# A change to a kernel

A Trainium2 kernel in raw Bass. Each change is traced through the code before it is run; then its result is given, and at the end why.

## The inputs

From the reference program:

~~~python
kernel_name = 'mk_prb_d4_jaxref_r8_e42a52'
~~~

The reference program's inputs, by name, type and shape:

~~~text
L0_attn_x: float32 [4, 512, 256]
L0_attn_A: float32 [256, 64]
L0_attn_B: float32 [256, 64]
L0_attn_C_w: float32 [256, 256]
L0_attn_C_b: float32 [256]
L0_attn_D_w: float32 [256, 256]
L0_attn_D_b: float32 [256]
L0_attn_log_delta: float32 [256]
L0_ffn_in_gamma: float32 [256]
L0_ffn_in_beta: float32 [256]
L0_ffn_agg_w: float32 [256, 256]
L0_ffn_agg_b: float32 [256]
L0_ffn_pn_gamma: float32 [256]
L0_ffn_pn_beta: float32 [256]
L0_ffn_d1_w: float32 [256, 1024]
L0_ffn_d1_b: float32 [1024]
L0_ffn_d2_w: float32 [1024, 256]
L0_ffn_d2_b: float32 [256]
L0_ffn_bc_w: float32 [256, 256]
L0_ffn_bc_b: float32 [256]
L0_ffn_gate_w: float32 [256, 256]
L0_ffn_gate_b: float32 [256]
L0_ffn_out_gamma: float32 [256]
L0_ffn_out_beta: float32 [256]
L1_ffn_gate_w: float32 [32, 256]
L1_ffn_gate_b: float32 [32]
L1_ffn_w_gate: float32 [32, 256, 128]
L1_ffn_b_gate: float32 [32, 128]
L1_ffn_w_up: float32 [32, 256, 128]
L1_ffn_b_up: float32 [32, 128]
L1_ffn_w_down: float32 [32, 128, 256]
L1_ffn_b_down: float32 [32, 256]
L2_attn_Wq: float32 [256, 1024]
L2_attn_Wk: float32 [256, 1024]
L2_attn_Wv: float32 [256, 2048]
L2_attn_Wg: float32 [256, 2048]
L2_attn_Ws: float32 [256, 1024]
L2_attn_Wo: float32 [2048, 256]
L2_attn_g_norm_weight: float32 [128]
L2_ffn_ln1_w: float32 [256]
L2_ffn_ln2_w: float32 [256]
L2_ffn_kv_d_w: float32 [256, 64]
L2_ffn_q_d_w: float32 [256, 64]
L2_ffn_k_u_w: float32 [64, 128]
L2_ffn_v_u_w: float32 [64, 256]
L2_ffn_q_u_w: float32 [64, 128]
L2_ffn_rope_k_w: float32 [256, 128]
L2_ffn_rope_q_w: float32 [64, 128]
L2_ffn_o_w: float32 [256, 256]
L2_ffn_sh_gate: float32 [256, 128]
L2_ffn_sh_up: float32 [256, 128]
L2_ffn_sh_down: float32 [128, 256]
L2_ffn_r_gate: float32 [7, 256, 128]
L2_ffn_r_up: float32 [7, 256, 128]
L2_ffn_r_down: float32 [7, 128, 256]
L2_ffn_router_w: float32 [256, 7]
L2_ffn_router_b: float32 [7]
L3_attn_qkv: float32 [256, 768]
L3_attn_o_proj: float32 [256, 256]
L3_attn_gamma: float32 [256]
L3_attn_beta: float32 [256]
L3_ffn_gate_w: float32 [256, 8]
L3_ffn_w0: float32 [8, 256, 512]
L3_ffn_w1: float32 [8, 256, 512]
L3_ffn_wo: float32 [8, 512, 256]
L3_ffn_decoder_segment_ids: int32 [4, 256]
L3_ffn_decoder_positions: int32 [4, 256]
~~~

## The kernel

This version passes the check below. Parts that the changes do not touch are left out, as marked.

~~~python
from contextlib import ExitStack
import numpy as np
import concourse.bass as bass
from concourse import mybir
F32 = mybir.dt.float32
ALU = mybir.AluOpType
ACT = mybir.ActivationFunctionType
AX = mybir.AxisListType
P = 128
ROW = 260
B, T, D = 4, 512, 256
TOK = B * T
TILES = TOK // P
DC = D // P
GROUPS = TILES // 2
TB = T // P
NEG = -1e30
C_ID, C_TRI, C_NEG, C_BLK, C_EVEN, C_HALF, C_ONE, C_COUNT = 0, 128, 256, 384, 512, 514, 530, 531
# ... lines 19 to 21 left out
C_BLOCKS = C_LEVELS + TILES
# ... lines 23 to 28 left out
    def __init__(self, eng, sem, base=0, total=None):
        self.eng, self.sem, self.base, self.total, self.n = eng, sem, base, total, 0
# ... lines 31 to 39 left out
class Stage:
    def __init__(self, nc, keep, scope, name):
        self.nc, self.keep, self.scope, self.name = nc, keep, scope, name
# ... lines 43 to 46 left out
    def sb(self, name, shape):
        return self.scope.enter_context(self.nc.sbuf_tensor(f"{self.name}_{name}", shape, F32))
# ... lines 49 to 52 left out
    def ps(self, name, shape):
        return self.scope.enter_context(self.nc.psum_tensor(f"{self.name}_{name}", shape, F32))
# ... lines 55 to 61 left out
        ins = pe.matmul(out, a, b, start=start and k == 0, stop=stop and k == 2, **kw)
# ... lines 63 to 77 left out
def col_group(t, g, p):
    return t[:].rearrange("d c (g q p) -> d c g q p", q=P, p=2)[:, :, g, :, p]
# ... lines 80 to 98 left out
    do(eng.scalar_tensor_tensor(out=var[:], in0=raw[:, :, 2], scalar=4.0 / D, in1=var[:],
                                op0=ALU.mult, op1=ALU.add))
    do(eng.scalar_tensor_tensor(out=var[:], in0=raw[:, :, 5], scalar=4.0 / D, in1=var[:],
                                op0=ALU.mult, op1=ALU.add))
# ... lines 103 to 107 left out
class Normalise:
    BANKS = 4
    def __init__(self, st, core, src, tok_out, out_T, eps, rms=False, gain=None, shift=None, also_load=None, ring=4,
                 turned=None, parts=2, row=None, banks=None):
        self.core, self.src, self.tok_out, self.out_T, self.eps, self.rms = core, src, tok_out, out_T, eps, rms
# ... lines 113 to 121 left out
            self.turned = st.ps("turned", [P, self.BANKS, 512]) if turned is None else turned
# ... lines 123 to 130 left out
        self.do = None
    def row_of(self, t):
        return self.tok_out[:, t, :] if self.tok_out is not None else self.row[t % self.ring]
    def bank(self, t):
# ... lines 135 to 143 left out
    def part_stats(self, dve, part):
        raw, tiles = self.raw, slice(part * self.PER, (part + 1) * self.PER)
        if self.do is None:
            self.do = Steps(dve, self.dve_step)
        do = self.do
# ... lines 149 to 160 left out
        do(dve.scalar_tensor_tensor(out=x, in0=raw[:, tiles, 2], scalar=4.0 / D, in1=x, op0=ALU.mult, op1=ALU.add))
        do(dve.scalar_tensor_tensor(out=x, in0=raw[:, tiles, 5], scalar=4.0 / D, in1=x, op0=ALU.mult, op1=ALU.add))
# ... lines 163 to 166 left out
    def tile_row(self, dve, t):
# ... lines 168 to 176 left out
        else:
            dve.tensor_scalar(self.row_of(t), self.src[:, t, :], self.mean[:, t:t + 1], self.rstd[:, t:t + 1],
                              ALU.subtract, ALU.mult).then_inc(self.rows_ready, 1)
# ... lines 180 to 187 left out
    def part_power(self, pool, part):
        tiles = slice(part * self.PER, (part + 1) * self.PER)
# ... lines 190 to 195 left out
    def tile_turn(self, pe, t):
# ... lines 197 to 199 left out
        for c in range(DC):
            ins = pe.transpose(self.bank(t)[:, c * P:(c + 1) * P], self.row_of(t)[:, c * P:(c + 1) * P], self.core.ident)
        ins.then_inc(self.rows_turned, 1)
    def tensor(self, pe, behind=None):
        for t in range(TILES):
            self.tile_turn(pe, t)
            if behind is not None and t >= 2:
                pe.wait_ge(self.rows_taken, t - 1)
                behind(t - 2)
        if behind is not None:
            for t in range(TILES - 2, TILES):
                pe.wait_ge(self.rows_taken, t + 1)
                behind(t)
    def tile_out(self, act, t):
        act.wait_ge(self.rows_turned, t + 1)
        out, turned = col_group(self.out_T, t // 2, t % 2), self.bank(t)[:, 0:D]
        if not self.n_gain:
            act.activation(out, turned.rearrange("p (c q) -> p c q", c=DC), ACT.Copy).then_inc(self.rows_taken, 1)
            return
        for c in range(DC):
            if self.shift is not None:
                ins = act.activation(out[:, c, :], turned[:, c * P:(c + 1) * P], ACT.Identity,
                                     bias=self.gs[:, 1, c:c + 1], scale=self.gs[:, 0, c:c + 1])
# ... lines 223 to 234 stand in the diff
        Normalise.__init__(self, st, core, src, tok_out, None, eps, also_load=w.load_first)
        self.dst, self.w, self.hi_out = dst, w, st.sem("hi_out")
    def vector(self, dve):
        for part in range(self.parts):
            self.part_stats(dve, part)
        for t in range(TILES + self.BEHIND):
            if t < TILES:
                self.tile_row(dve, t)
            if t >= self.BEHIND:
                n = t - self.BEHIND
                dve.wait_ge(self.hi_out, n + 1)
                lo, hi = (col_group(x, n // 2, n % 2) for x in (self.dst.lo, self.dst.hi))
                dve.tensor_tensor(lo, self.bank(n)[:, 0:D].rearrange("p (c q) -> p c q", c=DC), hi.bitcast(F32),
                                  ALU.subtract).then_inc(self.rows_taken, 1)
    def gpsimd(self, pool):
# ... lines 250 to 252 left out
        pool.tensor_tensor(w.parts.lo[:, 0, :], w.raw[:, 0, :], w.parts.hi[:, 0, :].bitcast(F32), ALU.subtract
                           ).then_inc(w.split, B)
    def scalar(self, act):
        w = self.w
        for t in range(TILES):
            if t == self.AT:
                act.wait_ge(w.arrived[0], 96)
                act.activation(w.parts.hi[:, 0, :], w.raw[:, 0, :], ACT.Copy).then_inc(w.hi_ready, B)
            act.wait_ge(self.rows_turned, t + 1)
            act.activation(col_group(self.dst.hi, t // 2, t % 2),
                           self.bank(t)[:, 0:D].rearrange("p (c q) -> p c q", c=DC), ACT.Copy).then_inc(self.hi_out, 1)
# ... lines 264 to 303 left out
def layer0_mix(nc, st, core, w, gsT, gateT, last_rows, also_store):
    sem = st.sem
    HC = w.HIDDEN // P
# ... lines 307 to 316 left out
    turned, hidden_turned, to_all, out_rows = pS[:, 0:DC * B], pS[:, 8:8 + HC * B], pS[:, 48:48 + DC * B], pS[0:B, 256:512]
# ... lines 318 to 326 left out
    with nc.Block() as block:
# ... lines 328 to 332 left out
        def _(pe):
            def project(n):
                m, kind = n // 3, n % 3
                b, o = m // DC, m % DC
                here = core.xnT[:, :, b * T:(b + 1) * T]
                if kind == 0:
                    out, weight, ready = pD[:, m % 2, :], w.d, s["d_ready"]
                    if m >= 2:
                        pe.wait_ge(s["sig_ready"], m - 1)
                elif kind == 1:
                    out, weight, ready = pC[:, m % 2, :], w.c, s["c_ready"]
                    if m >= 2:
                        pe.wait_ge(s["sig_used"], m - 1)
                else:
                    out, weight, ready = pG[:], w.g, s["g_ready"]
                    if m >= 1:
                        pe.wait_ge(s["gate_ready"], m)
                for c in range(DC):
                    ins = pe.matmul(out, weight[:, c, o * P:(o + 1) * P], here[:, c, :], start=(c == 0),
                                    stop=(c == DC - 1))
                ins.then_inc(ready, 1)
# ... lines 354 to 362 left out
            done = 0
# ... lines 364 to 372 left out
            for b in range(KS):
# ... lines 374 to 387 left out
                for half in range(2):
                    pe.wait_ge(s["h_biased"], 2 * b + half + 1)
                    for h in range(HC // 2):
                        at = B * (half * (HC // 2) + h)
# ... lines 392 to 412 left out
        def _(act):
# ... lines 414 to 429 left out
            done = 0
# ... lines 431 to 519 left out
def layer0_join(nc, st, core, w, gsT, gateT):
    sem = st.sem
    y, gain = core.xn, w.out_norm[:, 0, :]
    SLOTS, HALF = 4, TILES // 2
# ... lines 524 to 527 left out
    sums, ff = st.ps("sums", [P, SLOTS, 512]), st.ps("ff", [P, SLOTS, 512])
    names = "diag_ready sums_back ff_back rows_copied x_added y_ready stats dve_step var_ready rstd_ready gained added".split()
    s = {n: sem(n) for n in names}
    with nc.Block() as block:
        @block.scalar
        def _(act):
# ... lines 534 to 540 left out
            for t in range(TILES):
# ... lines 542 to 544 left out
                act.activation(row[:, t % SLOTS, :], sums[:, t % SLOTS, 0:D], ACT.Copy).then_inc(s["rows_copied"], 1)
# ... lines 546 to 559 left out
        def _(pool):
            for half in range(2):
                tiles = slice(half * HALF, (half + 1) * HALF)
# ... lines 563 to 570 left out
        def _(dve):
            do = Steps(dve, s["dve_step"])
            for half in range(2):
                tiles = slice(half * HALF, (half + 1) * HALF)
# ... lines 575 to 580 left out
                dve.wait_ge(s["y_ready"], (half + 1) * HALF)
                dve.bn_stats(raw[:, tiles.stop - 1, :], y[:, tiles.stop - 1, :]).then_inc(s["stats"], 1)
                dve.wait_ge(s["stats"], (half + 1) * HALF)
# ... lines 584 to 593 left out
            def add(t):
                dve.wait_ge(s["gained"], t + 1)
                dve.wait_ge(s["rstd_ready"], t // HALF + 1)
# ... lines 597 to 599 left out
            for t in range(TILES):
                dve.scalar_tensor_tensor(out=y[:, t, :], in0=y[:, t, :], scalar=mean[:, t:t + 1], in1=gain,
                                         op0=ALU.subtract, op1=ALU.mult).then_inc(s["gained"], 1)
# ... lines 603 to 605 left out
class Attention1:
    HD, H2, PAD = 16, 8, 32
    def __init__(self, st, core, slots, bank4):
        HD, H2, PAD = self.HD, self.H2, self.PAD
        self.core, self.slots = core, slots
        self.keys, self.e = st.sb("keys", [P, 2, DC, P]), st.sb("e", [P, 2, H2, P])
        self.vals, self.sums = st.sb("vals", [P, 2, H2, PAD]), st.sb("sums", [P, 2, DC, P])
        self.inv, self.part = st.sb("inv", [P, 2, H2]), st.sb("part", [P, 2, H2, HD])
        self.ps = bank4[:].rearrange("q j (p c k) -> q j p c k", p=2, c=DC)
        self.po = st.ps("out", [P, 2, 2, DC, P])
        (self.ones, self.keys_ready, self.vals_ready, self.scores_ready, self.exp_ready, self.masked, self.summed,
         self.sums_copied, self.out_ready, self.inv_ready, self.scaled, self.tile_done) = (st.sem(n) for n in (
             "ones keys_ready vals_ready scores_ready exp_ready masked summed sums_copied out_ready inv_ready scaled "
             "tile_done").split())
# ... lines 620 to 623 left out
    def gpsimd(self, pool):
        pool.memset(self.vals[:], 1.0).then_inc(self.ones, 1)
    def tensor(self, pe):
        heads = [(c, j) for c in range(DC) for j in range(4)]
        def scores(g, p, first=False):
            pe.wait_ge(self.keys_ready, 2 * g + p + 1)
            if not first:
                pe.wait_ge(self.exp_ready, 2 * g + p)
            for c, j in heads:
                rows = self.keys[32 * j:32 * j + 32, p, c, :]
                ins = pe.matmul(self.ps[:, j, p, c, :], rows, rows, start=True, stop=True)
            ins.then_inc(self.scores_ready, 1)
        def values(g, p):
# ... lines 637 to 642 stand in the diff
            ins.then_inc(self.summed, 1)
        def back(g, p):
            pe.wait_ge(self.sums_copied, 2 * g + p + 3)
            pe.wait_ge(self.tile_done, 2 * g + p + 1)
            for c in range(DC):
                ins = pe.transpose(self.po[:, p, 1, c, :], self.sums[:, p, c, :], self.core.ident)
            ins.then_inc(self.out_ready, 1)
        pe.sem_inc(self.summed, 2)
        pe.sem_inc(self.out_ready, 2)
        scores(0, 0, first=True)
        scores(0, 1)
        values(0, 0)
        with pe.Fori(0, GROUPS - 1) as g:
            scores(g + 1, 0)
            values(g, 1)
            back(g, 0)
            scores(g + 1, 1)
            values(g + 1, 0)
            back(g, 1)
        values(GROUPS - 1, 1)
        back(GROUPS - 1, 0)
        back(GROUPS - 1, 1)
    def scalar(self, act):
        core, HD = self.core, self.HD
        def key_rows(g, p):
            act.activation(self.keys[:, p, :, :], col_group(core.xnT, g, p), ACT.Copy,
                           scale=core.consts[:, C_EVEN + p:C_EVEN + p + 1]).then_inc(self.keys_ready, 1)
        def value_rows(g, p):
            act.wait_ge(self.summed, 2 * g + p + 1)
            act.activation(self.vals[:, p, :, 0:HD],
                           self.own(core.xn[:, bass.ds(2 * g + p, 1), :].rearrange("q t d -> q (t d)"), p),
                           ACT.Copy).then_inc(self.vals_ready, 1)
        def weights(g, p):
            act.wait_ge(self.scores_ready, 2 * g + p + 1)
            act.activation(self.e[:, p, :, :].rearrange("q (c j) k -> q j c k", c=DC), self.ps[:, :, p, :, :], ACT.Exp,
                           scale=HD ** -0.5).then_inc(self.exp_ready, 1)
        def copy_sums(g, p):
            act.wait_ge(self.summed, 2 * g + p + 3)
            act.wait_ge(self.out_ready, 2 * g + p + 1)
            act.activation(self.sums[:, p], self.po[:, p, 0], ACT.Copy).then_inc(self.sums_copied, 1)
        act.sem_inc(self.sums_copied, 2)
        key_rows(0, 0)
        key_rows(0, 1)
        act.wait_ge(self.ones, 1)
        value_rows(0, 0)
        weights(0, 0)
        value_rows(0, 1)
        with act.Fori(0, GROUPS - 1) as g:
            key_rows(g + 1, 0)
            weights(g, 1)
            copy_sums(g, 0)
            value_rows(g + 1, 0)
            key_rows(g + 1, 1)
            weights(g + 1, 0)
            copy_sums(g, 1)
            value_rows(g + 1, 1)
        weights(GROUPS - 1, 1)
        copy_sums(GROUPS - 1, 0)
        copy_sums(GROUPS - 1, 1)
    def vector(self, dve):
        core, HD, H2 = self.core, self.HD, self.H2
        def mask(g, p):
            dve.wait_ge(self.exp_ready, 2 * g + p + 1)
            dve.tensor_tensor(self.e[:, p, :, :], self.e[:, p, :, :], core.blk.unsqueeze(1).to_broadcast([P, H2, P]),
                              ALU.mult).then_inc(self.masked, 1)
        def finish(g, p):
            n = 2 * g + p
            dve.wait_ge(self.out_ready, n + 3)
            o = self.po[:, p, 1].rearrange("q c (j d) -> q (c j) d", d=self.PAD)
            dve.reciprocal(self.inv[:, p, :], o[:, :, HD]).then_inc(self.inv_ready, 1)
            dve.wait_ge(self.inv_ready, n + 1)
            dve.tensor_tensor(self.part[:, p, :, :], o[:, :, 0:HD],
                              self.inv[:, p, :].unsqueeze(2).to_broadcast([P, H2, HD]), ALU.mult
                              ).then_inc(self.scaled, 1)
            dve.wait_ge(self.scaled, n + 1)
            x = self.own(core.x[:, bass.ds(n, 1), :].rearrange("q t d -> q (t d)"), p)
            dve.tensor_tensor(x, x, self.part[:, p, :, :], ALU.add).then_inc(self.tile_done, 1)
# ... lines 720 to 731 stand in the diff
    WQ, WC = 3 * DC * P, 3 * DC * P + 2 * DC * 2 * P
    def __init__(self, st, dram, raw):
        self.dram, self.PV = dram, 2 * P
        self.raw, self.parts = raw, st.sb_parts("w", [P, 2, self.WC])
        self.o = st.sb("w_o", [P, 2, 2, D])
        self.arrived, self.hi_ready, self.split = [st.sem("w0_in"), st.sem("w1_in")], st.sem("w_hi"), st.sem("w_split")
    def qks(self, t, slot):
# ... lines 739 to 741 left out
    def load(self, sp, slot, hp):
        for k, n in enumerate(("Ws", "Wq", "Wk")):
# ... lines 744 to 746 left out
        for k, n in enumerate(("Wv", "Wg")):
# ... lines 748 to 755 left out
def layer2_abc(nc, st, core, dram, a, w, aT, w2):
# ... lines 757 to 759 left out
    PER = 2 * B
    ROUNDS = HP // 2
    ones = core.consts[:, C_ONE:C_ONE + 1].to_broadcast([P, T])
# ... lines 763 to 792 left out
    FILL = {n: k for k, n in enumerate("s q k v0 v1 g0 g1 kt et rt hv".split())}
# ... lines 794 to 796 left out
    def bank(name):
# ... lines 798 to 811 left out
    with nc.Block() as block:
# ... lines 813 to 852 left out
        def _(pe):
            pe.wait_ge(s["zeros"], 1)
            def ring_free(name, u):
                n = FILL[name]
                if n >= 3:
                    by = taken_by[n - 3]
                    per = per_unit.get(by, 1)
                    step = 1 if n - 3 in (FILL["v0"], FILL["g0"]) else per
# ... lines 861 to 878 left out
            def project_tokens(name, half, u, k):
# ... lines 880 to 882 left out
                for t in range(2):
                    at = b * T + (2 * half + t) * P
# ... lines 885 to 896 left out
            def scores(u, k):
# ... lines 898 to 989 left out
            def unit(u, k, first, last):
                kn = (k + 1) % PER
                def project(steps):
                    if not last:
                        part(steps, u + 1, kn)
# ... lines 995 to 1084 left out
        def _(dve):
# ... lines 1086 to 1107 left out
            def mask(ready, dst, done, u):
                dve.wait_ge(s[ready], u + 1)
                for h in range(2):
                    dve.tensor_tensor(dst[:, h], pst[:, h], tri8, ALU.mult).then_inc(s[done], 1)
# ... lines 1112 to 1201 left out
class Attention2Weights:
    def __init__(self, st, dram, row):
        LAT = 64
        at = 0
        def place(k, n):
# ... lines 1207 to 1224 left out
def layer2_attention(nc, st, core, dram, aT, w):
# ... lines 1226 to 1228 left out
    VW = HD + 1
# ... lines 1230 to 1234 left out
    nm, past = st.sb("nm", [P, 2, TB, P]), st.sb("past", [P, 4, 3])
    mask = st.scope.enter_context(nc.sbuf_tensor(st.name + "_mask", [P, 5, P], r32))
# ... lines 1237 to 1251 left out
    def place(key, *by):
# ... lines 1253 to 1265 left out
    for g in range(G + 2):
        for pair in range(2):
            behind = g - 2 if pair == 0 else g - 1
# ... lines 1269 to 1299 left out
    with nc.Block() as block:
# ... lines 1301 to 1307 left out
            def project(b):
                x = [aT[:, c, b * T:(b + 1) * T] for c in range(DC)]
                ps = free(("low", b))
                for c in range(DC):
                    ins = pe.matmul(ps[:, 0, :], w_kvq[:, c, :], x[c], start=(c == 0), stop=(c == DC - 1))
                ins.then_inc(s["low_ready"], 1)
                lo = low[:, b % 2]
                for o_ in range(DC):
                    cols = slice(o_ * P, (o_ + 1) * P)
                    k, q = free(("k", b, o_)), free(("q", b, o_))
                    for c in range(DC):
                        pe.matmul(k[:, 0, :], w_kr[:, c, cols], x[c], start=(c == 0), stop=False)
                    for c in range(DC):
                        pe.matmul(k[:, 1, :], w_kt[:, c, cols], x[c], start=(c == 0), stop=(c == DC - 1))
                    pe.wait_ge(s["low_copied"], b + 1)
                    pe.matmul(k[:, 0, :], w_low[0:LAT, 0, cols], lo[0:LAT, :], start=False, stop=True
                              ).then_inc(s["rot_ready"], 1)
                    pe.matmul(q[:, 0, :], w_low[LAT:P, 0, cols], lo[LAT:P, :], start=True, stop=True)
                    vp = free(("v", b)) if o_ == 0 else slot["v", b]
                    pe.matmul(q[:, 1, :], w_low[LAT:P, 1, cols], lo[LAT:P, :], start=True, stop=True
                              ).then_inc(s["rot_ready"], 1)
                    for t in range(2):
                        at = (2 * o_ + t) * P
                        ins = pe.matmul(vp[:, o_, t * D:(t + 1) * D], lo[0:LAT, at:at + P], w_low[0:LAT, 1, :],
                                        start=True, stop=True)
                ins.then_inc(s["v_ready"], 1)
# ... lines 1334 to 1499 left out
        def _(dve):
# ... lines 1501 to 1521 left out
            for g in range(G):
                p = g % 2
                spare = HD * (1 - p)
                top = nm[:, p, :, spare:P:32].rearrange("q b h -> q h b")
# ... lines 1526 to 1583 left out
    s.routed, s.experts, s.top, s.kind, s.weigh = 32, 32, 4, "swiglu", "softmax"
# ... lines 1585 to 1591 left out
    s.routed, s.experts, s.top, s.kind, s.weigh = 7, 8, 2, "silu", "sigmoid"
# ... lines 1593 to 1598 left out
    s.routed, s.experts, s.top, s.kind, s.weigh = 8, 8, 2, "silu", "softmax"
    s.factor = 1.0
    return s
def route(nc, st, core, spec, aT, cw, a, first_loads, first_hi, first_lo):
    sem = st.sem
    a_hi = sem("a_hi")
    R, K = spec.routed, spec.top
    E8 = max(R, 8)
    w, bias = st.sb("w", [P, DC, R]), st.sb("bias", [P, R])
    scores = st.sb("scores", [P, TILES, E8])
    top = st.sb("top", [P, TILES, 8])
    which = st.scope.enter_context(nc.sbuf_tensor(st.name + "_which", [P, TILES, 8], mybir.dt.uint32))
    weight, hit = st.sb("weight", [P, TILES, K]), st.sb("hit", [P, TILES, R])
    total = st.sb("total", [P, TILES])
    logits = st.ps("logits", [P, TILES, 32])
    w_in, products, step, act_done = sem("w_in"), sem("products"), sem("step"), sem("act_done")
    picked, at_score = sem("picked"), sem("at_score")
# ... lines 1616 to 1622 left out
    with nc.Block() as block:
# ... lines 1624 to 1671 left out
        def _(dve):
# ... lines 1673 to 1703 left out
            numbers = core.consts[:, C_COUNT:C_COUNT + R].unsqueeze(1).to_broadcast([P, TILES, R])
            if spec.experts > R:
                do(dve.memset(cw[:, :, R:spec.experts], spec.factor))
            for k in range(K):
                to = cw[:, :, 0:R] if k == 0 else hit[:]
# ... lines 1709 to 1723 left out
def experts(nc, st, core, spec, aT):
    sem = st.sem
    E = spec.experts
    I = spec.gate.shape[2]
    MC = I // P
# ... lines 1729 to 1732 left out
    PER = BLOCKS * MC
    STEPS = U * PER
    LAG = 3 if spec.kind == "swiglu" else 2
# ... lines 1736 to 1738 left out
    PIECES = WC // PIECE
# ... lines 1740 to 1784 left out
    py = st.ps("py", [P, 2, 4, D])
# ... lines 1786 to 1792 left out
    def piece_after(k):
        u, r = k // PER, k % PER
        first = LAG if U == 2 else 0
        step = 3 if PIECES > 1 else 1
# ... lines 1797 to 1805 left out
    with nc.Block() as block:
# ... lines 1807 to 1899 left out
        def _(dve):
# ... lines 1901 to 1940 left out
            behind = 1 if swiglu else 0
            def body(i, first, last):
                for k in range(STEPS + (LAG + 1 if last else 0)):
# ... lines 1944 to 1949 left out
                    done = k - LAG - 1
# ... lines 1951 to 1953 left out
class Slots:
    def __init__(self, nc, st, layer, spec):
        self.spec = spec
        self.E, self.K, self.I = spec.routed, spec.top, spec.gate.shape[2]
# ... lines 1958 to 1960 left out
        self.xs = nc.dram_tensor(layer + "_slots_in", [rows, ROW], F32).ap()
        self.ys = nc.dram_tensor(layer + "_pairs_out", [PAIR_ROWS + self.K * TOK, D], F32).ap()
        self.cleared, self.scattered, self.loaded = st.sem("cleared"), st.sem("scattered"), st.sem("loaded")
        self.router_in, self.ROUTER = st.sem("router_in"), 16 * (1 + (spec.router_bias is not None))
        self.CLEARS = 4
    def clear(self, sp, zeros):
        n = self.blocks // (2 * self.CLEARS)
        for k in range(self.CLEARS):
            to = self.xs[k * n * 2 * P:(k + 1) * n * 2 * P, :].rearrange("(n q i) d -> q n (i d)", q=P, i=2)
            sp.dma_start(to, zeros[:].unsqueeze(1).to_broadcast([P, n, 2 * ROW])).then_inc(self.cleared, 16)
# ... lines 1971 to 1979 left out
        self.router_b = st.sb("router_b", [P, self.E]) if self.spec.router_bias is not None else None
    def load_router(self, sp):
        sp.dma_start(self.router[:], in_chunks(self.spec.router)).then_inc(self.router_in, 16)
        if self.router_b is not None:
            sp.dma_start(self.router_b[:], on_all_partitions(self.spec.router_bias, P)).then_inc(self.router_in, 16)
# ... lines 1985 to 1997 left out
        do(dve.scalar_tensor_tensor(out=spare[:], in0=marks[:, :, 0], scalar=0.0,
                                    in1=core.consts[:, C_SLOT + blocks.start:C_SLOT + blocks.stop],
                                    op0=ALU.is_equal, op1=ALU.mult))
# ... lines 2001 to 2003 left out
class Slots1(Slots):
    def place(self, st):
        E, I = self.E, self.I
# ... lines 2007 to 2011 left out
    STRIPS = 4
# ... lines 2013 to 2024 left out
    def load_rest(self, sp):
        spec = self.spec
        for k, b in enumerate((spec.gate_b, spec.up_b)):
            sp.dma_start(self.bias[:, :, k, :], on_all_partitions(b, P)).then_inc(self.loaded, 16)
        for j in range(self.STRIPS):
            sp.dma_start(self.down_b[j * self.E:(j + 1) * self.E, :], spec.down_b).then_inc(self.loaded, 16)
class Slots3(Slots):
    def load_in_route(self, sp):
        pass
    def place(self, st):
# ... lines 2035 to 2039 left out
    def load(self, sp):
        self.load_router(sp)
        for to, src, chunks in ((self.gate, self.spec.gate, DC), (self.up, self.spec.up, DC),
                                (self.down, self.spec.down, self.MC)):
            for c in range(chunks):
                sp.dma_start(to[:].rearrange("p e (c n) -> p e c n", c=chunks)[:, :, c, :],
                             src[:, c * P:(c + 1) * P, :].rearrange("e p n -> p e n")).then_inc(self.loaded, 16)
def slots_route(nc, st, core, r, aT, norm, beside=None, then=None):
# ... lines 2048 to 2053 stand in the diff
        if then is None:
# ... lines 2055 to 2080 stand in the diff
        def _(sp):
            norm.sync(sp)
            r.load_in_route(sp)
            if beside is not None:
                beside.sync(sp)
            if then is not None:
                sp.wait_ge(s["scratch_free"], 1)
                then.sync(sp)
        @block.gpsimd
        def _(pool):
            pool.memset(ones[:], 1.0).then_inc(s["ones_ready"], 1)
            norm.gpsimd(pool)
            if beside is not None:
                beside.gpsimd(pool)
            if then is not None:
                then.gpsimd(pool)
                pool.wait_ge(r.cleared, 16 * r.CLEARS)
                for k in range(K):
                    pool.wait_ge(s["slots_ready"], k + 1)
                    r.scatter(pool, core, k * TILES, (k + 1) * TILES)
# ... lines 2101 to 2128 stand in the diff
            act.wait_ge(s["centred"], 1)
            act.activation(r.weight[:], r.weight[:], ACT.Exp).then_inc(s["act_done"], 1)
            if r.cw is not None:
                act.wait_ge(s["centred"], 2)
                act.activation(r.cw[:], r.cw[:], ACT.Exp).then_inc(s["act_done"], 1)
            if then is not None:
                then.scalar(act)
        @block.vector
        def _(dve):
# ... lines 2138 to 2191 stand in the diff
            do(dve.reduce_sum(total[:], r.weight[:], AX.X))
# ... lines 2193 to 2198 stand in the diff
                mid = slice(k * PART, (k + 1) * PART)
                numbers = core.consts[:, C_BLOCKS + k * PART:C_BLOCKS + (k + 1) * PART]
                do(dve.tensor_tensor(past, upto[:].unsqueeze(1).to_broadcast([P, PART, E]),
                                     numbers.unsqueeze(2).to_broadcast([P, PART, E]), ALU.is_le))
                do(dve.reduce_sum(owner[:, mid], past, AX.X))
            do(dve.tensor_scalar(owner[:], owner[:], float(E - 1), None, ALU.min))
            do(dve.tensor_copy(r.owner_of[:], owner[:]))
            do(dve.tensor_scalar(owner[:], owner[:], 1.0, None, ALU.add))
            if then is not None:
                dve.sem_inc(s["scratch_free"], 1)
                then.vector(dve)
def add_pairs(dve, core, r, landed, back_in, added):
    for g in range(GROUPS):
        dve.wait_ge(back_in[g], 32)
        for k in range(r.K):
            for t in (2 * g, 2 * g + 1):
                if k:
                    dve.wait_ge(added, 2 * r.K * g + 2 * (k - 1) + t % 2 + 1)
                dve.scalar_tensor_tensor(out=core.x[:, t, :], in0=landed[:, t, k, :], scalar=r.weight[:, t, k:k + 1],
                                         in1=core.x[:, t, :], op0=ALU.mult, op1=ALU.add).then_inc(added, 1)
def slots_experts(nc, st, core, r):
    sem = st.sem
    spec, E, K, I, NB = r.spec, r.E, r.K, r.I, r.blocks
    NP, CH, XR, GR, HR, YR = NB // 2, 8, 2, 2, 3, 3
# ... lines 2223 to 2229 left out
    STRIPS, QUADS = r.STRIPS, TILES // r.STRIPS
# ... lines 2231 to 2234 left out
    ph, py = st.ps("ph", [P, 2, 512]), st.ps("py", [P, 2, 512])
# ... lines 2236 to 2240 left out
    back_in = [sem(f"back_in{g}") for g in range(GROUPS)]
    with nc.Block() as block:
# ... lines 2243 to 2256 left out
        def _(pe):
# ... lines 2258 to 2270 left out
            def gate_up(i, experts):
                pe.wait_ge(s["x_copied"], i + 1)
                if i >= 2:
                    pe.wait_ge(s["biased"], 2 * (i - 1))
# ... lines 2275 to 2373 left out
        def _(dve):
# ... lines 2375 to 2396 left out
            def clip(i):
                dve.wait_ge(s["biased"], 2 * i + 2)
                both = gu[:, i % GR].rearrange("p j k i -> p j (k i)")
# ... lines 2400 to 2423 left out
def slots_experts3(nc, st, core, r, out):
    sem = st.sem
    E, K, I, MC, NB = r.E, r.K, r.I, r.MC, r.blocks
# ... lines 2427 to 2435 left out
    px, ph, py = st.ps("px", [P, 512]), st.ps("ph", [P, 512]), st.ps("py", [P, 2, 512])
# ... lines 2437 to 2580 left out
def layer3_attention(nc, st, core, weights, aT, slots):
# ... lines 2582 to 2588 left out
    pv, ps = st.ps("pv", [P, TB, D]), st.ps("ps", [P, 3, T])
# ... lines 2590 to 2596 left out
    with nc.Block() as block:
        @block.gpsimd
        def _(pool):
# ... lines 2600 to 2604 left out
            PART = slots.PAIRS // (TB * B)
# ... lines 2606 to 2609 left out
        def _(pe):
# ... lines 2611 to 2618 left out
            def project(b):
                here = aT[:, :, b * T:(b + 1) * T]
                pe.wait_ge(s["qk_copied"], 1)
                if b >= 2:
                    pe.wait_ge(s["turned_copied"], 3 * (b - 1))
                for o in range(DC):
                    for c in range(DC):
                        ins = pe.matmul(pt[:, o, :], qk[:, c, o * P:(o + 1) * P], here[:, c, :],
                                        start=(c == 0), stop=(c == DC - 1))
                ins.then_inc(s["t_ready"], 1)
                pe.wait_ge(s["vo_copied"], 1)
                if b >= 1:
                    pe.wait_ge(s["v_copied"], b)
                if b >= 2:
                    pe.wait_ge(s["y_added"], b - 1)
                for t in range(TB):
                    for c in range(DC):
                        ins = pe.matmul(pv[:, t, :], here[:, c, t * P:(t + 1) * P], vo[:, c, :],
                                        start=(c == 0), stop=(c == DC - 1))
                ins.then_inc(s["v_ready"], 1)
            def scores(b):
# ... lines 2640 to 2743 left out
                dve.tensor_copy(prT[:, 1, P:T], turned_to(1)).then_inc(s["turned_copied"], 1)
                dve.wait_ge(s["turned"], 3 * b + 3)
                dve.tensor_copy(prT[:, 2, 2 * P:T], turned_to(2))
                dve.tensor_copy(prT[:, 3, 3 * P:T], turned_to(3)).then_inc(s["turned_copied"], 1)
# ... lines 2748 to 2755 left out
def build(nc, dram, out):
    with ExitStack() as keep:
        core, used, lasting = Core(), [], []
        def resident(name, shape):
            return keep.enter_context(nc.sbuf_tensor(name, shape, F32))
        core.x, core.rows = resident("x", [P, TILES, D]), resident("xn", [P, TILES, ROW])
        core.xn, core.marks = core.rows[:, :, 0:D], core.rows[:, :, D:ROW]
        core.consts = resident("consts", [P, C_END])
        core.ab_sum, core.bcT = resident("ab_sum", [P, DC]), resident("bcT", [P, DC, B])
        core.ident = core.consts[:, C_ID:C_ID + P]
        core.tri = core.consts[:, C_TRI:C_TRI + P]
        core.neg = core.consts[:, C_NEG:C_NEG + P]
        core.blk = core.consts[:, C_BLK:C_BLK + P]
# ... lines 2769 to 2800 left out
                aT = st.sb("aT", [P, DC, TOK])
# ... lines 2802 to 2896 left out
~~~

## The check

Each version is built for the chip and then run in the instruction-level simulator with its race detector on. The run must end, and the outputs must be finite and agree with the reference within bounds. A version can fail by a data race, a semaphore race, a deadlock, NaN or inf, wrong values, a read of memory that it has not written, or a refusal by the build. The simulator fills memory that was never written with NaN and refuses most reads of bytes that still belong to an earlier tile. The race detector takes semaphore waits and drains, with what follows from them, as order. Queue order serves between TensorE's matmuls and transposes, except in the row-tile case below; on another engine it does not order a compute instruction's write after an earlier compute instruction's read, whatever the distance. It also counts as data races, when nothing orders them, two engines on one PSUM bank and 32-partition quadrant, reads included; two matmuls from different row tiles of one tiling mode into one bank and quadrant; and two Pool instructions in which different Q7 cores both read or both write the same 16 partitions, the cores being counted from each operand's start partition. A wait on an engine's compute instruction covers its earlier compute instructions. Most reads of SBUF or PSUM bytes last written under another tensor's name are refused, padding included.

## Change 1, to the kernel above

~~~diff
--- before.py
+++ after.py
@@ -223,12 +223,14 @@
             else:
                 ins = act.activation(out[:, c, :], turned[:, c * P:(c + 1) * P], ACT.Copy, scale=self.gs[:, 0, c:c + 1])
         ins.then_inc(self.rows_taken, 1)
-    def scalar(self, act):
+    def scalar(self, act, behind=None):
         act.preload_act_table(ACT.Identity)
         if self.n_gain:
             act.wait_ge(self.gain_in, 16 * self.n_gain)
         for t in range(TILES):
             self.tile_out(act, t)
+            if behind is not None:
+                behind(t)
 class NormaliseSplit(Normalise):
     BEHIND, AT = 3, 8
     def __init__(self, st, core, src, tok_out, dst, eps, w):
@@ -637,6 +639,7 @@
             pe.wait_ge(self.masked, 2 * g + p + 1)
             pe.wait_ge(self.vals_ready, 2 * g + p + 1)
             pe.wait_ge(self.sums_copied, 2 * g + p + 1)
+            pe.wait_ge(self.tile_done, 2 * g + p + 1)
             for h, (c, j) in enumerate(heads):
                 ins = pe.matmul(self.po[32 * j:32 * j + 32, p, 0, c, :], self.vals[:, p, h, :], self.e[:, p, h, :],
                                 start=True, stop=True)
@@ -720,12 +723,12 @@
             dve.wait_ge(self.tile_done, n + 3)
         dve.sem_inc(self.tile_done, 2)
         mask(0, 0)
+        mask(0, 1)
         with dve.Fori(0, GROUPS - 1) as g:
-            mask(g, 1)
+            mask(g + 1, 0)
             finish(g, 0)
-            mask(g + 1, 0)
+            mask(g + 1, 1)
             finish(g, 1)
-        mask(GROUPS - 1, 1)
         finish(GROUPS - 1, 0)
         finish(GROUPS - 1, 1)
 class AbcWeights:
@@ -2048,6 +2051,8 @@
     sem = st.sem
     spec, E, K, NB = r.spec, r.E, r.K, r.blocks
     biased, w, router_b = r.router_b is not None, r.router, r.router_b
+    half_word = mybir.dt.bfloat16
+    ROUND = 8388608.0
     taken = 0
     def scratch(name, n):
         nonlocal taken
@@ -2055,26 +2060,35 @@
             return st.sb(name, [P, n])[:]
         taken += n
         return r.bias[:].rearrange("p e k i -> p (e k i)")[:, taken - n:taken]
+    by_tile, by_expert = "p (t e) -> p t e", "p (e t) -> p e t"
     scores, top = st.sb("scores", [P, TILES, E]), st.sb("top", [P, TILES, 8])
     which = st.scope.enter_context(nc.sbuf_tensor(st.name + "_which", [P, TILES, 8], mybir.dt.uint32))
-    hit, mine = scratch("hit", K * TILES * E).rearrange("p (k t e) -> p k t e", k=K, e=E), scores
-    member_rows = scratch("member", E * TILES)
-    member = member_rows.rearrange("p (e t) -> p t e", t=TILES)
-    sofar_rows = scratch("sofar", E * TILES)
-    sofar = sofar_rows.rearrange("p (e t) -> p e t", t=TILES)
-    at = scratch("at", TILES * E).rearrange("p (t e) -> p t e", e=E)
+    hit = scratch("hit", K * TILES * E // 2).bitcast(half_word).rearrange("p (k e t) -> p k e t", k=K, e=E)
+    mine = scores
+    member = scratch("member", E * TILES).rearrange(by_tile, e=E)
+    go_on, sofar_rows = scratch("go_on", E * TILES), scratch("sofar", E * TILES)
+    sofar = sofar_rows.rearrange(by_expert, e=E)
+    at = scratch("at", E * TILES).rearrange(by_expert, e=E)
     slot, total = st.sb("slot", [P, K, TILES]), st.sb("total", [P, TILES])
-    count, need, upto, base = (st.sb(n, [P, E]) for n in ("count", "need", "upto", "base"))
+    need, upto, base = (st.sb(n, [P, E]) for n in ("need", "upto", "base"))
     PARTS = NB // 32 if NB % 32 == 0 else 1
     PART = NB // PARTS
     past, owner = scratch("past", PART * E).rearrange("p (b e) -> p b e", e=E), r.owner
-    ones, behind = st.sb("ones", [P, P]), st.sb("behind", [P, P])
-    go_on = past[:, 0:TILES, :].rearrange("p t e -> p (t e)")
-    logits_bank, place_bank = st.ps("logits", [P, 512]), st.ps("place", [P, 512])
-    logits, place = (bank[:, 0:TILES * E].rearrange("p (t e) -> p t e", t=TILES)
-                     for bank in (logits_bank, place_bank))
-    counts = logits_bank
-    names = "ones_ready products step picked members counted ranked slots_ready centred act_done scratch_free".split()
+    ones, behind = (st.scope.enter_context(nc.sbuf_tensor(st.name + "_" + n, [P, P], half_word))
+                    for n in ("ones", "behind"))
+    sofar_bank, place_bank = st.ps("sums", [P, 512]), st.ps("place", [P, 512])
+    sums_rows = sofar_bank[:, 0:E * TILES]
+    sums, place = (bank[:, 0:E * TILES].rearrange(by_expert, e=E) for bank in (sofar_bank, place_bank))
+    STRIPS = E == 32
+    HALF = TILES // 2
+    halves = (slice(0, HALF), slice(HALF, TILES)) if STRIPS else (slice(0, TILES),)
+    if STRIPS:
+        logits = [then.po[:, h].rearrange("q a c k -> q (a c k)")[:, 0:HALF * E] for h in range(2)]
+        turned, turned_sb = sofar_bank[:, 0:2 * P], scratch("turned", 2 * P)
+    else:
+        logits = [st.ps("logits", [P, 512])[:, 0:TILES * E]]
+    names = ("ones_ready turned_ready turned_copied products step picked members summed ranked slots_ready centred "
+             "act_done scratch_free").split()
     s = {n: sem(n) for n in names}
     with nc.Block() as block:
         @block.sync
@@ -2101,28 +2115,53 @@
         @block.tensor
         def _(pe):
             def project(t):
+                for c in range(DC):
+                    ins = pe.matmul(logits[0][:, t * E:(t + 1) * E], col_group(aT, t // 2, t % 2)[:, c, :], w[:, c, :],
+                                    start=(c == 0), stop=(c == DC - 1))
+                if t == TILES - 1:
+                    ins.then_inc(s["products"], 1)
+            def project_half(h):
+                for c in range(DC):
+                    for j in range(4):
+                        g = 4 * h + j
+                        ins = pe.matmul(turned[32 * j:32 * j + 32, :], w[:, c, :], aT[:, c, g * 2 * P:(g + 1) * 2 * P],
+                                        start=(c == 0), stop=(c == DC - 1), skip_group_check=True)
+                ins.then_inc(s["turned_ready"], 1)
+            def turn_half(h):
+                pe.wait_ge(s["turned_copied"], h + 1)
+                for p in range(2):
+                    ins = pe.transpose(logits[h][:, p * P:(p + 1) * P], turned_sb[:, p::2], core.ident)
+                ins.then_inc(s["products"], 1)
+            def behind_tile(t):
                 if t == 0:
                     pe.wait_ge(r.router_in, r.ROUTER)
-                for c in range(DC):
-                    ins = pe.matmul(logits[:, t, :], col_group(aT, t // 2, t % 2)[:, c, :], w[:, c, :],
-                                    start=(c == 0), stop=(c == DC - 1))
-                ins.then_inc(s["products"], 1)
-            norm.tensor(pe, behind=project)
+                if not STRIPS:
+                    project(t)
+                elif t in (HALF - 1, TILES - 1):
+                    project_half(t // HALF)
+                if STRIPS and t in (HALF + 2, TILES - 1):
+                    turn_half(t // (TILES - 1))
+            norm.tensor(pe, behind=behind_tile)
             if beside is not None:
                 beside.tensor(pe)
-            pe.wait_ge(s["ones_ready"], 1)
-            pe.wait_ge(s["members"], 1)
-            pe.matmul(place, behind[:], member, start=True, stop=False)
-            pe.wait_ge(s["members"], 2)
-            pe.matmul(counts[:, 0:E], ones[:], sofar[:, :, TILES - 1], start=True, stop=True
-                      ).then_inc(s["counted"], 1)
-            pe.matmul(place, ones[:], sofar.rearrange("p e t -> p t e"), start=False, stop=True
-                      ).then_inc(s["ranked"], 1)
+            pe.wait_ge(s["ones_ready"], 2)
+            for h, tiles in enumerate(halves):
+                pe.wait_ge(s["members"], h + 1)
+                for left, out, done in ((ones, sums, "summed"), (behind, place, "ranked")):
+                    for k in range(K):
+                        ins = pe.matmul(out[:, :, tiles], left[:], hit[:, k, :, tiles], start=(k == 0), stop=(k == K - 1),
+                                        skip_group_check=True)
+                    ins.then_inc(s[done], 1)
             if then is not None:
                 then.tensor(pe)
         @block.scalar
         def _(act):
-            norm.scalar(act)
+            def behind_tile(t):
+                if STRIPS and t in (HALF + 2, TILES - 1):
+                    h = t // (TILES - 1)
+                    act.wait_ge(s["turned_ready"], h + 1)
+                    act.activation(turned_sb, turned, ACT.Copy).then_inc(s["turned_copied"], 1)
+            norm.scalar(act, behind=behind_tile)
             if beside is not None:
                 beside.scalar(act)
             act.preload_act_table(ACT.Exp)
@@ -2138,54 +2177,59 @@
             norm.vector(dve)
             do = Steps(dve, s["step"])
             levels = core.consts[:, C_LEVELS:C_LEVELS + TILES]
-            do(dve.tensor_scalar(go_on.rearrange("p (e t) -> p e t", t=TILES),
+            do(dve.tensor_scalar(go_on.rearrange(by_expert, e=E),
                                  levels.unsqueeze(1).to_broadcast([P, E, TILES]), 0.0, None, ALU.is_gt))
-            dve.wait_ge(s["ones_ready"], 1)
-            do(dve.tensor_tensor(behind[:], core.tri, ones[:], ALU.subtract))
+            dve.tensor_scalar(behind[:], core.tri, 1.0, None, ALU.subtract).then_inc(s["ones_ready"], 1)
             do(dve.tensor_copy(core.marks[:, :, 0], core.consts[:, C_IDS:C_IDS + TILES]))
             if beside is not None:
                 beside.vector(dve)
             dve.wait_ge(r.router_in, r.ROUTER)
-            dve.wait_ge(s["products"], TILES)
-            if biased:
-                do(dve.tensor_tensor(scores[:], logits, router_b[:].unsqueeze(1).to_broadcast([P, TILES, E]), ALU.add))
-            else:
-                do(dve.tensor_copy(scores[:], logits))
-            for t in range(TILES):
-                dve.max(top[:, t, :], scores[:, t, :]).then_inc(s["picked"], 1)
-            for t in range(TILES):
-                dve.wait_ge(s["picked"], t + 1)
-                dve.max_index(which[:, t, :], top[:, t, :], scores[:, t, :]).then_inc(s["picked"], 1)
-            dve.wait_ge(s["picked"], 2 * TILES)
+            for h, tiles in enumerate(halves):
+                n = tiles.stop - tiles.start
+                dve.wait_ge(s["products"], h + 1)
+                if STRIPS:
+                    got = logits[h].rearrange("q (p j e) -> q j p e", p=2, e=E)
+                    to = scores[:, tiles, :].rearrange("q (j p) e -> q j p e", p=2)
+                    add = router_b[:].unsqueeze(1).unsqueeze(1).to_broadcast([P, n // 2, 2, E])
+                else:
+                    got, to = logits[0].rearrange(by_tile, e=E), scores[:]
+                    add = router_b[:].unsqueeze(1).to_broadcast([P, n, E]) if biased else None
+                if biased:
+                    do(dve.tensor_tensor(to, got, add, ALU.add))
+                else:
+                    do(dve.tensor_copy(to, got))
+                for t in range(tiles.start, tiles.stop):
+                    dve.max(top[:, t, :], scores[:, t, :]).then_inc(s["picked"], 1)
+                for t in range(tiles.start, tiles.stop):
+                    dve.wait_ge(s["picked"], tiles.start + t + 1)
+                    dve.max_index(which[:, t, :], top[:, t, :], scores[:, t, :]).then_inc(s["picked"], 1)
+                dve.wait_ge(s["picked"], 2 * tiles.stop)
+                numbers = core.consts[:, C_COUNT:C_COUNT + E].unsqueeze(2).to_broadcast([P, E, n])
+                for k in range(K):
+                    chosen = which[:, tiles, k].unsqueeze(1).to_broadcast([P, E, n])
+                    do(dve.tensor_tensor(hit[:, k, :, tiles], numbers, chosen, ALU.is_equal))
+                dve.sem_inc(s["members"], 1)
             do(dve.tensor_scalar(core.marks[:, :, 1:K], which[:, :, 1:K], 1.0, None, ALU.add))
-            numbers = core.consts[:, C_COUNT:C_COUNT + E].unsqueeze(1).to_broadcast([P, TILES, E])
-            for k in range(K):
-                do(dve.tensor_tensor(hit[:, k], numbers, which[:, :, k:k + 1].to_broadcast([P, TILES, E]),
-                                     ALU.is_equal))
-            do(dve.tensor_tensor(member, hit[:, 0], hit[:, 1], ALU.add))
-            for k in range(2, K):
-                do(dve.tensor_tensor(member, member, hit[:, k], ALU.add))
-            dve.sem_inc(s["members"], 1)
-            dve.tensor_tensor_scan(sofar_rows, go_on, member_rows, 0.0, ALU.mult, ALU.add
-                                   ).then_inc(s["members"], 1)
             dve.tensor_tensor(r.weight[:], top[:, :, 0:K], top[:, :, 0:1].to_broadcast([P, TILES, K]), ALU.subtract
                               ).then_inc(s["centred"], 1)
+            dve.wait_ge(s["summed"], len(halves))
+            do(dve.tensor_tensor_scan(sofar_rows, go_on, sums_rows, 0.0, ALU.mult, ALU.add))
+            do(dve.tensor_scalar(need[:], sofar[:, :, TILES - 1], 1.0 / P, (P / 2 - 0.5) / P, ALU.mult, ALU.add))
+            do(dve.tensor_scalar(need[:], need[:], ROUND, None, ALU.add))
+            do(dve.tensor_scalar(need[:], need[:], ROUND, None, ALU.subtract))
+            do(dve.tensor_tensor_scan(upto[:], core.consts[:, C_ONE:C_ONE + 1].to_broadcast([P, E]), need[:], 0.0,
+                                      ALU.mult, ALU.add))
+            do(dve.tensor_tensor(base[:], upto[:], need[:], ALU.subtract))
+            do(dve.tensor_scalar(base[:], base[:], float(P), -1.0, ALU.mult, ALU.add))
+            do(dve.tensor_tensor(sofar, sofar, base[:].unsqueeze(2).to_broadcast([P, E, TILES]), ALU.add))
+            dve.wait_ge(s["ranked"], len(halves))
+            do(dve.tensor_tensor(at, place, sofar, ALU.add))
             if r.cw is not None:
                 dve.tensor_tensor(r.cw[:], scores[:], top[:, :, 0:1].to_broadcast([P, TILES, E]), ALU.subtract
                                   ).then_inc(s["centred"], 1)
-            dve.wait_ge(s["counted"], 1)
-            do(dve.tensor_copy(count[:], counts[:, 0:E]))
-            steps = past[:, 0:TILES, :].rearrange("p t e -> p e t")
-            do(dve.tensor_tensor(steps, count[:].unsqueeze(2).to_broadcast([P, E, TILES]),
-                                 levels.unsqueeze(1).to_broadcast([P, E, TILES]), ALU.is_gt))
-            do(dve.reduce_sum(need[:], steps, AX.X))
-            do(dve.tensor_tensor_scan(upto[:], ones[:, 0:E], need[:], 0.0, ALU.mult, ALU.add))
-            do(dve.tensor_tensor(base[:], upto[:], need[:], ALU.subtract))
-            do(dve.tensor_scalar(base[:], base[:], float(P), -1.0, ALU.mult, ALU.add))
-            dve.wait_ge(s["ranked"], 1)
-            do(dve.tensor_tensor(at, place, base[:].unsqueeze(1).to_broadcast([P, TILES, E]), ALU.add))
+                dve.wait_ge(s["centred"], 2)
             for k in range(K):
-                do(dve.tensor_tensor(mine[:], hit[:, k], at, ALU.mult))
+                do(dve.tensor_tensor(mine[:].rearrange("p t e -> p e t"), hit[:, k], at, ALU.mult))
                 do(dve.reduce_sum(slot[:, k, :], mine[:], AX.X))
                 dve.tensor_copy(r.row_of[:, k, :], slot[:, k, :]).then_inc(s["slots_ready"], 1)
             dve.wait_ge(s["act_done"], 1 + (r.cw is not None))
@@ -2193,6 +2237,10 @@
             do(dve.reciprocal(total[:], total[:]))
             do(dve.tensor_tensor(r.weight[:], r.weight[:], total[:].unsqueeze(2).to_broadcast([P, TILES, K]), ALU.mult))
             if r.cw is not None:
+                both = member.rearrange("p t e -> p e t")
+                do(dve.tensor_tensor(both, hit[:, 0], hit[:, 1], ALU.add))
+                for k in range(2, K):
+                    do(dve.tensor_tensor(both, both, hit[:, k], ALU.add))
                 do(dve.tensor_tensor(member, member, total[:].unsqueeze(2).to_broadcast([P, TILES, E]), ALU.mult))
                 do(dve.tensor_tensor(r.cw[:], r.cw[:], member, ALU.mult))
             for k in range(PARTS):
~~~

### Trace

1. The diff, hunk by hunk.
- Hunk 1: `Normalise.scalar` gains a `behind(t)` callback after each `tile_out`.
- Hunk 2: `Attention1.values` gains `pe.wait_ge(self.tile_done, 2 * g + p + 1)` before the matmuls into `po[.., p, 0]`.
- Hunk 3: `Attention1.vector` is reordered: `mask(0, 1)` moves ahead of the loop, and the loop becomes `mask(g+1,0)`, `finish(g,0)`, `mask(g+1,1)`, `finish(g,1)`. Semaphores: `exp_ready`, `masked`, `out_ready`, `tile_done`.
- Hunk 4: new names `half_word`, `ROUND`.
- Hunk 5: `hit`, `ones`, `behind` become bf16; `go_on` gets its own scratch; new `turned_sb`; PSUM `sums`, `place`; for `E == 32`, `logits` alias `then.po` and `turned` aliases `sofar_bank[:, 0:256]`; new semaphores `turned_ready`, `turned_copied`, `summed`.
- Hunk 6: TensorE `project_half`, `turn_half`, and per-half groups into `sums` and `place`; ScalarE copies `turned` to `turned_sb`.
- Hunk 7: VectorE routing per half, a scan of `sums_rows`, rounding, a new wait on `centred`.
- Hunk 8: `member` is built late from `hit`.

2. Hunk 2, the new wait. `dve.sem_inc(self.tile_done, 2)` presets the count, so `values(g, p)` with n = 2g+p needs finish(n-2) done. `back(g, p)` already waits for the same value. PE order is values(0,0), scores(1,0), values(0,1), back(0,0), scores(1,1), values(1,0). values(1,0) needs `tile_done >= 3`, that is finish(0,0), which needs `out_ready >= 3` from back(0,0), issued earlier on PE. On PE alone the wait is satisfiable.

3. Hunk 3, prologue. mask(0,0) waits `exp_ready >= 1`, mask(0,1) waits `>= 2`. weights(0,1) needs `scores_ready >= 2`; scores(0,1) needs `exp_ready >= 1`. Before it ScalarE runs value_rows(0,1) (`summed >= 2`, preset) and key_rows(1,0) (no wait). Both masks complete.

4. First trip, g = 0: can mask(1,0) run before finish(0,0)? It waits `exp_ready >= 3`, from weights(1,0). ScalarE order: key_rows(1,0), weights(0,1), copy_sums(0,0), value_rows(1,0), key_rows(1,1), weights(1,0).
- copy_sums(0,0): `summed >= 3` from values(0,0), which needs `masked >= 1`, `vals_ready >= 1`, `sums_copied >= 1`, `tile_done >= 1`, all met; `out_ready >= 1` is preset.
- value_rows(1,0): `summed >= 3`, met.
- weights(1,0): `scores_ready >= 3` from scores(1,0), needing `keys_ready >= 3`, `exp_ready >= 2`, met.
No link needs finish(0,0). weights(1,0) overwrites `e[:, 0]` after ScalarE waited `summed >= 3`, which covers values(0,0) and, through `masked`, mask(0,0). finish(0,0) then needs back(0,0): values(0,1) (`masked >= 2`, `tile_done >= 2`) and `sums_copied >= 3` are both available.

5. mask(1,1) before finish(0,1)? It waits `exp_ready >= 4`, from weights(1,1), in ScalarE's trip g = 1. Ahead of it stand copy_sums(0,1) (`summed >= 4` from values(0,1), `out_ready >= 2`), value_rows(1,1) (`summed >= 4`) and key_rows(2,0). scores(1,1) needs `keys_ready >= 4`, `exp_ready >= 3`, and follows back(0,0). All met without finish(0,1). PE meanwhile runs values(1,0) (`masked >= 3`, `tile_done >= 3`) and back(0,1) (`sums_copied >= 4`), giving `out_ready = 4` for finish(0,1).

6. Middle and last trips. At g = 3, mask(4,1) needs weights(4,1), hence copy_sums(3,1), hence values(3,1) with `tile_done >= 8`, finish(2,1), done in the previous VectorE trip. At g = 6, mask(7,1) needs `exp_ready >= 16`, from `weights(GROUPS - 1, 1)` after the loop, which needs scores(7,1) inside PE's last trip, after back(6,0) with `tile_done >= 13`, finish(5,0). Masks total 2 + 14 = 16, in the order n = 0..15, so the counts on `masked` keep their meaning. No cycle forms.

7. `po` banks: `[P, 2, 2, DC, P]` gives 512 fp32 per parity, one bank each. finish(n) reads bank p; values(n+2) now waits for it. copy_sums(n+2) follows values(n+2) through `summed`, and finish(n) follows back(n), which follows copy_sums(n). The three engines are serialised per bank.

8. `turned` and `turned_sb`, E = 32, HALF = 8. project_half(0) at t = 7 follows `rows_taken >= 8` and `router_in`. ScalarE copies at t = 10 after `turned_ready >= 1`; project_half(0) is issued after tile_turn(9) and needs only tile 7 taken, so no cycle. turn_half(0) at t = 10 waits `turned_copied >= 1`, which orders project_half(1) at t = 15 after that read. The second copy overwrites `turned_sb` after `turned_ready >= 2`; by the check's rule that wait covers turn_half(0), an earlier PE instruction. The four strips write different quadrants with `start=(c == 0)`, and the Trainium skill, "PSUM — Partial Sum Buffer", states that groups in different quadrants of one bank are independent. Index map: `turned_sb[:, p::2]` gives tile 2(4h+j)+p at column (p, j, e), matching `"q (p j e) -> q j p e"`. The first `sums` matmul follows turn_half(1), which waited `turned_copied >= 2`.

9. `picked`: half 0 waits t+1 (1..8), ends at 16; half 1 maxes reach 17..24, waits 8+t+1 = 17..24, ends at 32. `logits[0]` and `logits[1]` are different banks. `then.tensor` writes `po` after `members >= 2`, which follows VectorE's reads, provided `do` waits on each step; `Steps` is left out.

10. The `sums` and `place` groups. Half 1's `start` clears the bits of the whole bank, but half 0's group is complete and its data stays. Outputs `out[:, :, tiles]` are fp32 in PSUM, both operands bf16. With E·TILES = 512, the two halves cover the bank. The scan reads `sums` after `summed >= 2`, while PE writes `place`, another bank; `place` is read after `ranked >= 2`. Values: `behind = tri - 1` as before, so `place` + the scan of `sums` + `base` equals the earlier rank. `need` = round(count/128 + 63.5/128): count 0 gives 0, 1 gives 1, 128 gives 1, 129 gives 2, the ceiling.

11. `behind` and `ones`: PE waits `ones_ready >= 2`, one increment from Pool, one from VectorE, so both are needed. `ones` is now bf16; the memset `pool.memset(ones[:], 1.0)` is a unit-stride SBUF write.

12. `mine` aliases `scores`. The first write of `mine` follows `dve.wait_ge(s["centred"], 2)` when `r.cw` exists; otherwise the last readers are the `max_index` calls, covered by `picked >= 2 * tiles.stop`. ScalarE's `centred >= 1` and `>= 2` still map to `r.weight` and `r.cw` in that order.

13. Scratch for the `then` case, in fp32 words: hit 1024, member 512, go_on 512, sofar 512, at 512, past PART·32, turned 256, against 2048 + 3·512 + past before: smaller. PSUM drops one bank when `logits` uses `then.po`. `hit` is still read after `members`, by VectorE only and PE reads; `scratch_free` comes after `ranked`. Whether `then` is set whenever E = 32 is decided in lines left out.

14. Weighing. No printed line yields a cycle, race or wrong index. The riskiest new accesses are `logits` in `then.po`, closed by `pe.wait_ge(s["members"], h + 1)`, and the reuse of `sofar_bank`, closed by `pe.wait_ge(s["turned_copied"], h + 1)`. Residual risk lies with the builder's treatment of the strided matmul outputs and bf16 `is_equal` outputs, which the Trainium skill does not say. The forecast is a pass.

Verdict before the run: it passes the check (chance of passing: 66 in 100).

### Result

The version passed the check. It also gave the right result on a Trainium2 chip.

## Why change 1 passed

A near version failed with a data race:

~~~text
PsumBankConflict: PSUM bank conflict (core 0): PE WRITE(a1_out) and the earlier DVE READ(a1_out) both use PSUM bank 4, partitions 0-31, and nothing orders them: the earlier instruction is DVE instruction #360 and engine PE is only synchronized with DVE instructions through #359.
Prior Instruction I-2044 : DVE Reciprocal wait:S[a1_out_ready]>=R[DVE_tmp_2041] out=[dt.float32@a1_inv_set:[[16, 128], [1, 8]]] in=[dt.float32@a1_out_set+272:[[1024, 128], [32, 8]]]  update:S[a1_inv_ready]++1
[cut]
~~~

From that version to this one:

~~~diff
--- before.py
+++ after.py
@@ -640,4 +640,5 @@
             pe.wait_ge(self.vals_ready, 2 * g + p + 1)
             pe.wait_ge(self.sums_copied, 2 * g + p + 1)
+            pe.wait_ge(self.tile_done, 2 * g + p + 1)
             for h, (c, j) in enumerate(heads):
                 ins = pe.matmul(self.po[32 * j:32 * j + 32, p, 0, c, :], self.vals[:, p, h, :], self.e[:, p, h, :],
~~~

The weakest place is `po` in `Attention1`. Each parity fills one bank (2·2·128 = 512 fp32). `values` writes `po[.., p, 0]` and `finish` reads `po[:, p, 1]`: different columns, same bank. The rule comes from the check and from the Trainium skill, "PSUM — Partial Sum Buffer": two engines on one bank and 32-partition quadrant collide even at different addresses.

In the kernel before the change, VectorE ran `finish(g, 0)` ahead of `mask(g + 1, 0)`, so the wait on `masked` in `values(g + 1, 0)` also covered that read. The change puts the mask first, and that wait on `masked` no longer covers `finish(g, 0)`.

The near version's message shows this. PE is synchronized through DVE #359, likely that mask, while the `Reciprocal` I-2044 is #360 and reads `a1_out_set+272` (256 + 16: parity 0, transposed half, column `HD`). The writer is not named in the lines shown. It is a matmul of `values`, whose j = 0 output lies on partitions 0-31: `back` already waited on `tile_done`, and the one added line, which stands in `values`, removes the race.

`pe.wait_ge(self.tile_done, 2 * g + p + 1)` closes it. With the preset of 2, `values` for tile n waits for `finish` of tile n−2, the last reader of that bank: `values(1, 0)` needs 3, which `finish(0, 0)` gives. The near version on a chip: not run.

The trace in hindsight. Step 7 decided it: "values(n+2) now waits for it" is the order the near version lacked. It did not say that the reordering removed the cover from `masked`, and step 14 ranked `logits` and `sofar_bank` as riskier than this bank.

Step 13 is false in "PSUM drops one bank when `logits` uses `then.po`": `slots_route` held two banks before (`logits`, `place`) and holds two after (`sums`, `place`); without `STRIPS` it holds three.

Step 9 rested on the left-out `Steps`, step 13 on `then` being set when E = 32. The result settles step 14's doubts: the strided matmul outputs and bf16 `is_equal` outputs built and gave right values, on the chip too.

To carry over. When a change reorders instructions on an engine in raw Bass, list the earlier reads that each of its semaphore increments used to cover, and check per PSUM bank and quadrant, not per address, that the next TensorE write still waits for the last reader.
